# Start-up of the SSM kernel build: heads 0–7 as one group, heads 8–15 built before the barrier, events and residual loads moved

A Trainium2 kernel in Tile, reviewed for correctness before it was run.

## The reference

~~~python
import numpy as np
import jax
import jax.numpy as jnp
def _softmax(x, axis=-1):
    return jax.nn.softmax(x, axis=axis)
def _gelu(x):
    return jax.nn.gelu(x, approximate=True)
def _silu(x):
    return jax.nn.silu(x)
def _sigmoid(x):
    return jax.nn.sigmoid(x)
def _layernorm(x, axis=-1, eps=1e-05):
    m = jnp.mean(x, axis=axis, keepdims=True)
    v = jnp.var(x, axis=axis, keepdims=True)
    return (x - m) / jnp.sqrt(v + eps)
def _scatter_add(tgt, idx, src, axis=0):
    return tgt.at[idx].add(src)
def _segment_sum(src, seg, n):
    return jax.ops.segment_sum(src, seg, n)
kernel_name = 'mk_adaln_ffn_d1_seqx_r4_c95fc1'
def setup_inputs(seed: int=0):
    np.random.seed(seed)
    _w = jnp.asarray
    def _rec_inputs():
        import jax
        import jax.numpy as jnp
        _rk = jax.random.key(seed)
        x = -0.0003929 + 0.9999 * jax.random.normal(jax.random.fold_in(_rk, 1), (32, 64, 1024), jnp.float32)
        _lenS = 64 - jax.random.randint(jax.random.fold_in(_rk, 7), (32,), 0, max(1, 64 // 4) + 1, jnp.int32)
        _lenS2 = 64 - jax.random.randint(jax.random.fold_in(_rk, 8), (32,), 0, max(1, 64 // 4) + 1, jnp.int32)
        itok_B_8_3872 = jax.random.randint(jax.random.fold_in(_rk, 11), (32,), 8, 3873, jnp.int32)
        return (x, itok_B_8_3872)
    x, itok_B_8_3872 = _rec_inputs()
    def _L0_cond_setup():
        import math
        import jax, jax.numpy as jnp
        import numpy as np
        H, N, B, L = (64, 64, 16, 1024)
        DT_MIN, DT_MAX = (0.001, 0.1)
        def _get_kernel(log_dt, C, log_A_real, A_imag, length):
            Cc = C[..., 0] + 1j * C[..., 1]
            dt = jnp.exp(log_dt)
            A = -jnp.exp(log_A_real) + 1j * A_imag
            dtA = A * dt[:, None]
            P = dtA[:, :, None] * jnp.arange(length, dtype=jnp.float32)
            Cs = Cc * (jnp.exp(dtA) - 1.0) / A
            K = 2.0 * jnp.einsum('hn,hnl->hl', Cs, jnp.exp(P)).real
            return K
        key = jax.random.key(seed)
        ks = jax.random.split(key, 6)
        u = jax.random.normal(ks[0], (B, H, L), dtype=jnp.float32)
        length = jax.random.randint(ks[1], (B,), 0, L)
        log_dt = jax.random.uniform(ks[2], (H,), dtype=jnp.float32) * (math.log(DT_MAX) - math.log(DT_MIN)) + math.log(DT_MIN)
        C = jax.random.normal(ks[3], (H, N, 2), dtype=jnp.float32)
        log_A_real = jnp.log(0.5 * jnp.ones((H, N), dtype=jnp.float32))
        A_imag = math.pi * jnp.broadcast_to(jnp.arange(N, dtype=jnp.float32), (H, N))
        D = jax.random.normal(ks[4], (H,), dtype=jnp.float32)
        return {'u': u, 'length': length, 'log_dt': log_dt, 'C': C, 'log_A_real': log_A_real, 'A_imag': A_imag, 'D': D}
    _L0_cond_all = _L0_cond_setup()
    _L0_cond_in = {k: v for k, v in _L0_cond_all.items() if k in ('log_dt', 'C', 'log_A_real', 'A_imag', 'D')}
    del _L0_cond_all
    def _L0_ffn_setup():
        import jax, jax.numpy as jnp
        import numpy as np
        HIDDEN = 1024
        INTER = 2752
        GROUPSIZE = 128
        PACK = 8
        def dequant_gptq(qweight, scales, zeros, groupsize):
            K = qweight.shape[0] * PACK
            N = qweight.shape[1]
            k = jnp.arange(K)
            q = qweight[k // PACK, :] >> (k % PACK * 4)[:, None] & 15
            n = jnp.arange(N)
            z = zeros[:, n // PACK] >> (n % PACK * 4)[None, :] & 15
            s = scales.astype(jnp.float32)
            zp = (z.astype(jnp.float32) + 1.0) * s
            g = k // groupsize
            return q.astype(jnp.float32) * s[g] - zp[g]
        key = jax.random.key(seed)
        ks = jax.random.split(key, 11)
        imax = 2147483647
        G_h = HIDDEN // GROUPSIZE
        G_i = (INTER + GROUPSIZE - 1) // GROUPSIZE
        x = (jax.random.normal(ks[0], (2, 512, HIDDEN), dtype=jnp.float32) * 0.5).astype(jnp.float16)
        return {'x': x, 'gate_qweight': jax.random.randint(ks[1], (HIDDEN // PACK, INTER), 0, imax, dtype=jnp.int32), 'gate_scales': (jax.random.uniform(ks[2], (G_h, INTER), dtype=jnp.float32) * 0.01 + 0.001).astype(jnp.float16), 'gate_zeros': jax.random.randint(ks[3], (G_h, INTER // PACK), 0, imax, dtype=jnp.int32), 'up_qweight': jax.random.randint(ks[4], (HIDDEN // PACK, INTER), 0, imax, dtype=jnp.int32), 'up_scales': (jax.random.uniform(ks[5], (G_h, INTER), dtype=jnp.float32) * 0.01 + 0.001).astype(jnp.float16), 'up_zeros': jax.random.randint(ks[6], (G_h, INTER // PACK), 0, imax, dtype=jnp.int32), 'down_qweight': jax.random.randint(ks[7], (INTER // PACK, HIDDEN), 0, imax, dtype=jnp.int32), 'down_scales': (jax.random.uniform(ks[8], (G_i, HIDDEN), dtype=jnp.float32) * 0.01 + 0.001).astype(jnp.float16), 'down_zeros': jax.random.randint(ks[9], (G_i, HIDDEN // PACK), 0, imax, dtype=jnp.int32)}
    _L0_ffn_all = _L0_ffn_setup()
    _L0_ffn_in = {k: v for k, v in _L0_ffn_all.items() if k in ('gate_qweight', 'gate_scales', 'gate_zeros', 'up_qweight', 'up_scales', 'up_zeros', 'down_qweight', 'down_scales', 'down_zeros')}
    del _L0_ffn_all
    return {'x': x, 'itok_B_8_3872': itok_B_8_3872, 'L0_cond_log_dt': _L0_cond_in['log_dt'], 'L0_cond_C': _L0_cond_in['C'], 'L0_cond_log_A_real': _L0_cond_in['log_A_real'], 'L0_cond_A_imag': _L0_cond_in['A_imag'], 'L0_cond_D': _L0_cond_in['D'], 'L0_ffn_gate_qweight': _L0_ffn_in['gate_qweight'], 'L0_ffn_gate_scales': _L0_ffn_in['gate_scales'], 'L0_ffn_gate_zeros': _L0_ffn_in['gate_zeros'], 'L0_ffn_up_qweight': _L0_ffn_in['up_qweight'], 'L0_ffn_up_scales': _L0_ffn_in['up_scales'], 'L0_ffn_up_zeros': _L0_ffn_in['up_zeros'], 'L0_ffn_down_qweight': _L0_ffn_in['down_qweight'], 'L0_ffn_down_scales': _L0_ffn_in['down_scales'], 'L0_ffn_down_zeros': _L0_ffn_in['down_zeros']}
def reference(x, itok_B_8_3872, L0_cond_log_dt, L0_cond_C, L0_cond_log_A_real, L0_cond_A_imag, L0_cond_D, L0_ffn_gate_qweight, L0_ffn_gate_scales, L0_ffn_gate_zeros, L0_ffn_up_qweight, L0_ffn_up_scales, L0_ffn_up_zeros, L0_ffn_down_qweight, L0_ffn_down_scales, L0_ffn_down_zeros):
    import jax
    import jax.numpy as jnp
    def _L0_cond_ref(u, length, log_dt, C, log_A_real, A_imag, D):
        import math
        import jax, jax.numpy as jnp
        import numpy as np
        H, N, B, L = (64, 64, 16, 1024)
        DT_MIN, DT_MAX = (0.001, 0.1)
        def _get_kernel(log_dt, C, log_A_real, A_imag, length):
            Cc = C[..., 0] + 1j * C[..., 1]
            dt = jnp.exp(log_dt)
            A = -jnp.exp(log_A_real) + 1j * A_imag
            dtA = A * dt[:, None]
            P = dtA[:, :, None] * jnp.arange(length, dtype=jnp.float32)
            Cs = Cc * (jnp.exp(dtA) - 1.0) / A
            K = 2.0 * jnp.einsum('hn,hnl->hl', Cs, jnp.exp(P)).real
            return K
        Bq, Hq, Lq = u.shape
        mask = (jnp.arange(Lq) < length[:, None]).astype(u.dtype)
        u_m = u * mask[:, None, :]
        kernel = _get_kernel(log_dt, C, log_A_real, A_imag, Lq)
        n = 2 * Lq
        k_f = jnp.fft.rfft(kernel, n=n)
        u_f = jnp.fft.rfft(u_m, n=n)
        y = jnp.fft.irfft(u_f * k_f, n=n)[..., :Lq]
        y = y + u_m * D[:, None]
        return y * mask[:, None, :]
    def _L0_ffn_ref(x, gate_qweight, gate_scales, gate_zeros, up_qweight, up_scales, up_zeros, down_qweight, down_scales, down_zeros):
        import jax, jax.numpy as jnp
        import numpy as np
        HIDDEN = 1024
        INTER = 2752
        GROUPSIZE = 128
        PACK = 8
        def dequant_gptq(qweight, scales, zeros, groupsize):
            K = qweight.shape[0] * PACK
            N = qweight.shape[1]
            k = jnp.arange(K)
            q = qweight[k // PACK, :] >> (k % PACK * 4)[:, None] & 15
            n = jnp.arange(N)
            z = zeros[:, n // PACK] >> (n % PACK * 4)[None, :] & 15
            s = scales.astype(jnp.float32)
            zp = (z.astype(jnp.float32) + 1.0) * s
            g = k // groupsize
            return q.astype(jnp.float32) * s[g] - zp[g]
        B, S, H = x.shape
        x2 = x.reshape(-1, H).astype(jnp.float32)
        Wg = dequant_gptq(gate_qweight, gate_scales, gate_zeros, GROUPSIZE)
        Wu = dequant_gptq(up_qweight, up_scales, up_zeros, GROUPSIZE)
        Wd = dequant_gptq(down_qweight, down_scales, down_zeros, GROUPSIZE)
        gate = x2 @ Wg
        up = x2 @ Wu
        inter = gate * jax.nn.sigmoid(gate) * up
        out = (inter @ Wd).astype(jnp.float16)
        return out.reshape(B, S, H)
    x = x + _L0_ffn_ref(_L0_cond_ref(x, itok_B_8_3872, L0_cond_log_dt, L0_cond_C, L0_cond_log_A_real, L0_cond_A_imag, L0_cond_D), L0_ffn_gate_qweight, L0_ffn_gate_scales, L0_ffn_gate_zeros, L0_ffn_up_qweight, L0_ffn_up_scales, L0_ffn_up_zeros, L0_ffn_down_qweight, L0_ffn_down_scales, L0_ffn_down_zeros)
    return x
_drawn_inputs = setup_inputs
def setup_inputs(seed=0):
    import zlib
    import numpy as np
    out = dict(_drawn_inputs(seed))
    spreads = {'L0_cond_log_A_real': (-0.6931471824645996, 0.2)}
    factors = {}
    for name, (base, spread) in spreads.items():
        noise = np.random.default_rng([zlib.crc32(name.encode()), seed]).standard_normal(out[name].shape)
        drawn = base * np.exp(spread * noise) if base else spread * noise
        out[name] = jnp.asarray(drawn.astype(out[name].dtype))
    for name, factor in factors.items():
        out[name] = (out[name] * factor).astype(out[name].dtype)
    return out
~~~

## The kernel before

This version passed the check below.

Parts that the change does not touch are left out, as marked.

~~~python
from contextlib import ExitStack, nullcontext
import numpy as np
import concourse.bass as bass
import concourse.tile as tile
from concourse import mybir
from concourse._compat import with_exitstack
F32 = mybir.dt.float32
F16 = mybir.dt.float16
F8 = mybir.dt.float8e4
I32 = mybir.dt.int32
I8 = mybir.dt.int8
U8 = mybir.dt.uint8
U16 = mybir.dt.uint16
AF = mybir.ActivationFunctionType
ALU = mybir.AluOpType
SIZE = {F32: 4, I32: 4, F16: 2}
PSUM = bass.MemoryType.PSUM
DRAM = bass.MemoryType.DRAM
B, H, L, N = 32, 64, 1024, 64
INTER = 2752
GH, GI = 8, 22
NT = 43
NI = 21
PIECE, ZBYTES = 2048, 66560
DN_CUTS = [(0, 8), (8, 16), (16, 22)]
KSCALE = 64.0
PLACES = {("a", "pair"): 1, ("a", "single"): 2, ("b", "pair"): 3}
MAGIC = 12582912.0
RATES = {"first": (0.5, 4.6), "fill": (1.0, 0.8), "third": 0.5, "convs": 1.52}
HOP, MM, LANDING = 220.0, 215.7, 6000.0
LAG, HEAD_STARTS = 2, [4, 2, 1]
DVE_ROOM, ACT_ROOM = 1200.0, 1500.0
# ... lines 33 to 35 left out
TWO_PI = 6.283185307179586
EXPM1 = (0.00139338, 0.00836325, 0.04166646, 0.16666577, 0.5, 1.0)
def split_bits(v, *bits):
    parts = []
    for b in bits:
        e = np.floor(np.log2(abs(v)))
        q = 2.0 ** (e - b + 1)
        p = np.floor(v / q) * q
        parts.append(float(p))
        v -= p
    return parts + [float(np.float32(v))]
C1, C2, C3 = split_bits(TWO_PI, 8, 8)
NCONST = 109
def shape_constants():
# ... lines 50 to 59 left out
    return c
def head_coefficients(nc, side, co, temp, prm, sgn, h0, nh):
    t = lambda n=1: temp([128, n, nh], F32) if n > 1 else temp([128, nh], F32)
    ts, tt, stt = nc.vector.tensor_scalar, nc.vector.tensor_tensor, nc.vector.scalar_tensor_tensor
    gt, gs = side.tensor_tensor, side.tensor_scalar
    hs = slice(h0, h0 + nh)
    wide = lambda a: a.unsqueeze(1).to_broadcast([128, 2, nh])
    def expm1_parts(x):
        n = x.shape[1] if len(x.shape) == 3 else 1
# ... lines 69 to 85 left out
    aim, c2 = prm[:, 2, hs], prm[:, 3:5, hs]
    na, wh, wl = (co[k][:, hs] for k in ("na", "wh", "wl"))
    w, m = t(), t()
    stt(na, ea, -1.0, dt, ALU.mult, ALU.mult)
# ... lines 90 to 137 left out
    yield
    ab = co["ab"][:, :, hs]
    tt(wa, wa, wide(n0), ALU.mult)
    tt(wb, wb, wide(n1), ALU.mult)
# ... lines 142 to 144 left out
def decay_tables(nc, pool, co, cst, h0):
    xd = pool.tile([128, 8, 64], F32, name=f"xd{h0 // 8}", bufs=1, tag=f"xd{h0 // 8 % 4}")
    for h in range(8):
        nc.scalar.activation(xd[:, h, :], cst[:, 0:64], AF.Exp, scale=co["na"][:, h0 + h:h0 + h + 1])
    return xd
def decay_tables_wide(nc, pool, co, cst, h0, nh):
    xd = pool.tile([128, nh, 64], F32, name=f"xw{nh}")
    for h in range(0, nh, 8):
        nc.gpsimd.tensor_tensor(
            xd[:, h:h + 8], co["na"][:, h0 + h:h0 + h + 8].unsqueeze(2).to_broadcast([128, 8, 64]),
            cst[:, 0:64].unsqueeze(1).to_broadcast([128, 8, 64]), ALU.mult)
    yield
    nc.scalar.activation(xd, xd, AF.Exp)
    yield [xd[:, h:h + 8] for h in range(0, nh, 8)]
def phase_tables(nc, side, pool, co, cst, h0, nh):
    ts, tt, stt = nc.vector.tensor_scalar, nc.vector.tensor_tensor, nc.vector.scalar_tensor_tensor
    hs = slice(h0, h0 + nh)
    idx = cst[:, 0:64].unsqueeze(1).to_broadcast([128, nh, 64])
    per = lambda a, n: a[:, hs].unsqueeze(2).to_broadcast([128, nh, n])
    t = lambda name, n: pool.tile([128, nh, n], F32, name=name)
    off1, off2 = cst[:, 64:65], cst[:, 65:66]
    ph, pl = t("ph", 64), t("pl", 64)
    tt(ph, per(co["wh"], 64), idx, ALU.mult)
    yield
    side.tensor_tensor(pl, per(co["wl"], 64), idx, ALU.mult)
    r1, r2 = t("r1", 64), t("r2", 32)
    yield
# ... lines 172 to 185 left out
def kernel_factors(nc, pool, co, xd, s1, s2, h0, nh):
    tt, stt = nc.vector.tensor_tensor, nc.vector.scalar_tensor_tensor
    per = lambda a: a[:, h0:h0 + nh].unsqueeze(2).to_broadcast([128, nh, 32])
    t = lambda name: pool.tile([128, 8, 32], F32, name=name, bufs=2)[:, :nh, :]
    e1, e2 = t("e1t"), t("e2t")
    stt(e2, s1[:, :, :32], 1.0, xd[:, :, :32], ALU.subtract, ALU.mult)
    stt(e1, s1[:, :, 32:], 1.0, per(co["ab"][:, 0]), ALU.subtract, ALU.mult)
    yield
    stt(s2, s2, 1.0, per(co["ab"][:, 1]), ALU.subtract, ALU.mult)
    tt(e1, e1, s2, ALU.add)
    last = tt(e1, e1, xd[:, :, 32:], ALU.mult)
    return e1, e2, last
class Later:
    def __init__(self, make, *args):
# ... lines 200 to 206 left out
class ScratchPool:
    def __init__(self, take):
        self.take = take
    def tile(self, shape, dtype, name, bufs=None):
        return self.take(shape, dtype, name)
def every(gen):
    for _ in gen:
        pass
# ... lines 215 to 218 left out
class Core:
    def __init__(self, ctx, tc, io):
        self.tc, self.nc, self.io = tc, tc.nc, io
        pool = lambda name, **k: ctx.enter_context(tc.tile_pool(name=name, **k))
        self.keep = pool("keep", bufs=1)
        self.cv = pool("cv", bufs=2)
        self.fw = pool("fw", bufs=2)
        self.up_stack = ctx.enter_context(ExitStack())
        self.up = self.up_stack.enter_context(tc.tile_pool(name="up", bufs=4, side="right"))
        self.dram = pool("dram", bufs=1, space=DRAM)
        self.ps, self.ps_stack, self.ps_mode = {}, {}, {}
        for place in "ba":
# ... lines 231 to 235 left out
        self.kpad = self.dram.tile([H, 2, 1152], F16, name="kpad")
        self.xrp = None
        self.dm, self.known, self.ready = {}, set(), set()
        self.marks = {}
        self.sg, self.t0, self.us, self.raw = {}, {}, {}, {}
        self.passed, self.loaded, self.fac = {}, {}, {}
        keep = self.keep
        self.w = keep.tile([128, NI, 2, GH, 128], F8, name="w")
        self.wmix = keep.tile([128, GH, 128], F8, name="wmix")
        self.x = [[keep.tile([128, 8, 512], F16, name=f"x{k}{b}") for k in "hl"] for b in range(2)]
        self.ihl = keep.tile([128, 21, 2, 512], F16, name="ihl")
        self.ic = [keep.tile([128, 512], F16, name=f"ic{b}") for b in range(2)]
        self.spill = self.dram.tile([21, 128, 2, 512], F16, name="spill")
        self.zc = self.dram.tile([128, ZBYTES // 128], U8, name="zc")
    def banks(self, place, mode):
        if self.ps_mode.get(place) != mode:
            self.ps_stack[place].close()
            self.ps[place] = self.ps_stack[place].enter_context(self.tc.tile_pool(
# ... lines 254 to 261 left out
    def psum(self, name, place="a"):
        shape = [128, 2 if self.ps_mode[place] == "pair" else 1, 512]
        return self.ps[place].tile(shape, F32, name=name, tag=place)
    def pool_first(self, out, a, b, op):
        with self.tc.high_priority(offset=300):
            self.nc.gpsimd.tensor_tensor(out, a, b, op)
    def dve(self, ns, ready=0.0):
        self.td = max(self.td, ready) + ns
# ... lines 270 to 284 left out
    def scratch(self, tiles):
# ... lines 286 to 302 left out
        return take
    def after(self, key):
        return self.tc.issue_after(self.marks[key]) if key in self.marks else nullcontext()
    def mark(self, key, inst):
        self.marks[key] = inst.ins
    def load_params(self, take):
        nc, io = self.nc, self.io
        self.prm = take([128, 5, H], F32)
        nc.sync.dma_start(self.prm, io["prm"])
        self.cst = self.keep.tile([128, NCONST], F32, name="cst")
        nc.sync.dma_start(self.cst, io["cst"])
    def load_small(self):
        nc, io, take = self.nc, self.io, self.take
        self.lens = take([128, B], I32)
        nc.sync.dma_start(self.lens, io["lens"])
        self.sgu = take([128, NT, GH], F16)
        nc.sync.dma_start(self.sgu, io["sgu"])
        self.sdn = take([128, GH, GI], F16)
        nc.sync.dma_start(self.sdn, io["sdn"])
    def zero_points(self, take):
        nc = self.nc
        ts, stt = nc.vector.tensor_scalar, nc.vector.scalar_tensor_tensor
        raw = take([128, ZBYTES // 512], I32)
        nc.sync.dma_start(raw, self.io["zeros"])
        t = take([128, ZBYTES // 512], I32)
        lanes, out = raw.bitcast(U16), t.bitcast(U16)
        ts(out, lanes, 4, 0x0F00, ALU.logical_shift_right, ALU.bitwise_and)
        ts(lanes, lanes, 0x000F, None, ALU.bitwise_and)
        nc.vector.tensor_tensor(out, out, lanes, ALU.bitwise_or)
        ts(out, out, 0x3F3F, None, ALU.bitwise_xor)
        nc.sync.dma_start(self.zc, t.bitcast(U8))
    def masks(self):
        nc = self.nc
        lf = self.take([128, B], F32)
        nc.vector.tensor_copy(lf, self.lens)
        self.mask = self.keep.tile([128, 8, B], F32, name="mask")
        nc.vector.tensor_tensor(
            self.mask,
            self.cst[:, 68:76].unsqueeze(2).to_broadcast([128, 8, B]),
            lf.unsqueeze(1).to_broadcast([128, 8, B]),
            ALU.is_lt,
        )
        nc.vector.tensor_scalar(self.mask, self.mask, 1.0 / KSCALE, None, ALU.mult)
    def scale_ratios(self, s16, nt, g, name, last_factor):
        nc, keep = self.nc, self.keep
        ratio = keep.tile([128, nt, g - 1], F32, name=name + "r")
        last = keep.tile([128, nt], F32, name=name + "l")
        s, z = self.take([128, nt, g], F32), self.take([128, nt, g], F32)
        with self.after("act"):
            nc.scalar.copy(s, s16)
        for t0, t1, p0, p1, f in last_factor:
            nc.scalar.mul(last[p0:p1, t0:t1], s[p0:p1, t0:t1, g - 1], f)
        nc.vector.tensor_scalar(z, s, 0.0, 2.0 ** -60, ALU.is_equal, ALU.mult)
        nc.vector.tensor_tensor(s, s, z, ALU.add)
        for t0 in range(0, nt, 11):
            t1 = min(nt, t0 + 11)
            nc.vector.reciprocal(z[:, t0:t1], s[:, t0:t1])
        nc.vector.tensor_tensor(ratio, s[:, :, : g - 1], z[:, :, 1:], ALU.mult)
        return ratio, last
    def make_kernel(self, pool, h0, nh, place):
        nc = self.nc
        e1, e2 = self.fac[h0]
        q = self.psum("kq", place)[:32, 0, :32 * nh].rearrange("p (h n) -> p h n", n=32)
        nc.tensor.matmul(q, self.cst[0:1, 76:108], self.dm[h0 // 16][:, h0 % 16:h0 % 16 + nh], start=True, stop=False, skip_group_check=True)
        for h in range(nh):
            nc.tensor.matmul(q[:, h, :], e1[:, h, :], e2[:, h, :], start=False, stop=(h == nh - 1),
                             skip_group_check=True)
        kb = pool.tile([32, 2, 8, 32], F16, name="kb", bufs=2)[:, :, :nh, :]
        self.mark("act", nc.scalar.activation(kb[:, 0], q, AF.Copy, scale=KSCALE))
        self.mark(("kb", h0), nc.vector.scalar_tensor_tensor(kb[:, 1], q, KSCALE, kb[:, 0], ALU.mult, ALU.subtract))
        for k in range(2):
            (nc.scalar if h0 < 24 else nc.sync).dma_start(
                self.kpad[h0:h0 + nh, k, 128:].rearrange("h (a b) -> a h b", b=32), kb[:, k])
        self.known.update(range(h0, h0 + nh))
    def taps(self, pool, h0):
        if h0 // 16 not in self.dm:
            dm = pool.tile([1, 16, 32], F32, name="dm") if h0 >= 32 else self.take([1, 16, 32], F32)
            self.nc.sync.dma_start(dm, self.io["dpad"][:, h0:h0 + 16, :])
            self.dm[h0 // 16] = dm
    def tables(self, pool, h0, nh, key=None):
        held = h0 >= 24
        steps = phase_tables(self.nc, self.nc.vector, pool, self.co, self.cst, h0, nh)
        while True:
            try:
                with self.after("dve" if held else key), self.after("act" if held else None):
                    next(steps)
            except StopIteration as done:
                self.tab, sq_op = done.value[:2], done.value[2]
                self.mark(("r", h0), done.value[3])
                break
            self.dve(800)
            yield
        self.mark(("sq", h0), sq_op)
        self.act(5000)
        yield
        yield from self.pause(5000)
    def factors(self, pool, h0, nh, xd):
        steps = kernel_factors(self.nc, pool, self.co, xd, *self.tab, h0, nh)
        while True:
            try:
                with self.after("dve" if h0 >= 24 else None):
                    next(steps)
            except StopIteration as done:
                self.fac[h0] = done.value[:2]
                self.mark(("e", h0), done.value[2])
                break
            self.dve(800)
            yield
        self.dve(800)
        yield
    def decays(self, take, starts):
        steps = decay_tables_wide(self.nc, ScratchPool(take), self.co, self.cst, starts[0], 8 * len(starts))
        next(steps)
        for _ in range(4):
            yield
        with self.after("act"):
            xds = next(steps)
        self.act(2000 * len(xds))
# ... lines 421 to 423 left out
    def conv_fetch(self, k):
        self.raw[k] = [self.take([128, 32 * B], d) for d in (F32, F16, F16)]
        self.us[k] = [r.rearrange("p (c h b) -> p c h b", h=4, b=B) for r in self.raw[k]]
        self.nc.sync.dma_start(self.raw[k][0], self.io["xF"][k])
    def conv_split(self, k, act, dve):
        u, uh, ul = self.us[k]
        with self.after(act):
            self.nc.scalar.copy(uh, u)
        with self.after(dve):
            self.nc.vector.tensor_tensor(ul, u, uh, ALU.subtract)
        self.us[k] = uh, ul
    def conv_load(self, h0):
        nc = self.nc
        u = self.cv.tile([128, 8, 4, B], F32, name="u", bufs=1)
        self.mark("sp", nc.sync.dma_start(u.rearrange("p c h b -> p (c h b)"), self.io["xF"][h0 // 4]))
        uh = self.cv.tile([128, 8, 4, B], F16, name="uh")
        ul = self.cv.tile([128, 8, 4, B], F16, name="ul")
        with self.after("act"):
            nc.scalar.copy(uh, u)
        self.act(1000)
        with self.after("dve"):
            nc.vector.tensor_tensor(ul, u, uh, ALU.subtract)
        self.dve(1200)
        return uh, ul
    def toeplitz(self, h):
        halves = lambda t: t.rearrange("p (k l) -> p k l", k=2)
        if h < 8 or h == 15:
            j = h % 15
            t0 = halves(self.w[:, 5 + 2 * j:7 + 2 * j].rearrange("p i k g w -> p (i k g w)").bitcast(F16))
        elif 11 <= h < 15:
            t0 = halves(self.raw[h - 11][0].bitcast(F16))
        elif 19 <= h < 22:
            t0 = halves(self.raw[h - 18][0].bitcast(F16))
        else:
            t0 = self.cv.tile([128, 2, L], F16, name="t0", bufs=3)
        load = self.nc.sync.dma_start(
            t0, bass.AP(self.kpad.tensor, self.kpad.offset + h * 2304 + 1, ap=[[1, 128], [1152, 2], [1, L]])
        )
        self.mark("sp", load)
        return t0
    def conv_head(self, hh):
        nc = self.nc
# ... lines 466 to 469 left out
        for k in range(hh, hh + (16 if hh < 16 else 6 if hh < 32 else 3)):
            if k not in self.t0 and (k // 16 == hh // 16 or hh >= 32) and k in self.known:
                self.t0[k] = self.toeplitz(k)
        uh, ul = self.us[hh // 4]
        t0 = self.t0[hh]
        if h % 2 == 0:
            self.cq = self.psum("cq")[:, 0].rearrange("p (c h b) -> p c h b", h=2, b=B)
        q = self.cq
        for d in range(8):
            self.pe(40 * (8 - d))
            for k, (lw, uu) in enumerate(((0, uh), (0, ul), (1, uh))):
                nc.tensor.matmul(
                    q[:, d:, h % 2, :], t0[:, lw, 128 * d:128 * d + 128], uu[:, 0:8 - d, h % 4, :],
                    start=(d == 0 and k == 0 and h % 2 == 0), stop=(d == 7 and k == 2 and h % 2 == 1),
                    skip_group_check=True,
                )
            yield
        if h % 2 == 1:
            ts = slice(32 * (h - 1), 32 * (h + 1))
            y = self.cv.tile([128, 8, 2, B], F32, name="y", bufs=2)
            yv = y.rearrange("p g h b -> p g (h b)")
            xh, xl = self.x[hh // 16 % 2]
            with self.tc.high_priority(offset=100), nullcontext():
                masked = nc.vector.tensor_tensor(y, q, self.mask.unsqueeze(2).to_broadcast([128, 8, 2, B]), ALU.mult)
                self.mark(("y", hh), masked)
                self.mark("dve", masked)
                self.mark("act", nc.scalar.copy(xh[:, :, ts], yv))
                split = nc.vector if h == 15 else nc.gpsimd
                split.tensor_tensor(xl[:, :, ts], yv, xh[:, :, ts], ALU.subtract)
            self.act(570, self.dve(680, self.tp + HOP) + HOP)
# ... lines 500 to 502 left out
    def unpack(self, dst, src, z0, key, act=False):
# ... lines 504 to 506 left out
        z = self.up.tile([128, PIECE], U8, name="z")[:, :n]
        with self.after("sp"):
            nc.sync.dma_start(raw, bass.AP(src.tensor, src.offset, ap=[[src.ap[0][0], 64], [0, 2], [1, n]]))
            self.mark("sp", nc.sync.dma_start(z, bass.AP(self.zc.tensor, self.zc.offset + z0, ap=[[0, 128], [1, n]])))
        due = self.tp + LANDING
        yield
        yield from self.pause(due - self.tp)
        with self.after("dve"):
            nc.vector.tensor_scalar(dst.bitcast(U16), dst.bitcast(U16), self.cst[:, 67:68].bitcast(I32), 0x0F0F,
                                    ALU.logical_shift_right, ALU.bitwise_and)
        self.dve(250 + n / 8)
        cuts = list(range(0, n, 1024)) + [n]
        for a, b in zip(cuts, cuts[1:]):
            lanes = dst[:, a:b].bitcast(I32)
            nc.gpsimd.tensor_tensor(lanes, lanes, z[:, a:b].bitcast(I32), ALU.add)
        yield
        yield from self.pause(2800)
        for a, b in zip(cuts, cuts[1:]):
            if act:
                with self.after("act"):
                    nc.scalar.activation(dst[:, a:b], raw[:, a:b], AF.Identity, bias=self.cst[:, 108:109], saturate=False)
            else:
                with self.after("dve"):
                    nc.vector.tensor_scalar(dst[:, a:b], raw[:, a:b], -64.0, None, ALU.add, saturate=False)
                self.dve(250 + (b - a) / 2)
# ... lines 532 to 549 left out
    def products(self, i, b, v):
# ... lines 551 to 553 left out
        else:
            hl = self.fw.tile([128, 2, 512], F16, name="spill", bufs=1)
# ... lines 556 to 558 left out
        if b == 1:
            nc.gpsimd.dma_start(self.spill[i], hl)
    def rescale_two(self, q, cols):
        if self.on_dve(1240, 1180):
# ... lines 563 to 576 left out
    def gu_one(self, i, b, place):
# ... lines 578 to 591 left out
        sg = self.fw.tile([128, 2, 512], F32, name="sg", tag="sg", bufs=2)[:, 0]
        nc.scalar.activation(sg, q[:, 0], AF.Silu, scale=self.lgu[:, i:i + 1])
        sg_end = self.act(580, self.tp + HOP)
        v = self.fw.tile([128, 2, 512], F32, name="v", bufs=1)[:, 0]
        nc.vector.scalar_tensor_tensor(v, q[:, 1], self.lgu[:, NI + i:NI + i + 1], sg, ALU.mult, ALU.mult)
        self.bank_free[place].append(self.dve(660, sg_end + HOP) + HOP)
        self.products(i, b, v)
        yield
    def gu_pair(self, ct, place):
# ... lines 601 to 614 left out
        if ct < 21:
            sg = self.fw.tile([128, 2, 512], F32, name="sg", tag="sg", bufs=2)
            nc.scalar.activation(sg, q, AF.Silu, scale=last)
            self.bank_free[place].append(self.act(1130, self.tp + HOP) + HOP)
            self.sg[ct] = sg
        elif ct < 42:
            v = self.fw.tile([128, 2, 512], F32, name="v", bufs=1)
            nc.vector.scalar_tensor_tensor(v, q, last, self.sg.pop(ct - 21), ALU.mult, ALU.mult)
            self.bank_free[place].append(self.dve(1280, self.tp + HOP) + HOP)
            for b in range(2):
                self.products(ct - 21, b, v[:, b])
        else:
            sg = self.fw.tile([128, 2, 512], F32, name="sg", tag="sg", bufs=2)
            v = self.fw.tile([128, 2, 512], F32, name="v", bufs=1)
            lo, hi = slice(0, 64), slice(64, 128)
            nc.scalar.activation(sg[hi], q[lo], AF.Silu, scale=last[lo])
            nc.vector.scalar_tensor_tensor(v[hi], q[hi], last[hi], sg[hi], ALU.mult, ALU.mult)
            self.bank_free[place].append(self.dve(1280, self.act(1130, self.tp + HOP) + HOP) + HOP)
            self.act(1040, self.td + HOP)
            self.dve(1000, self.ta + HOP)
# ... lines 635 to 638 left out
    def dn_pair(self, k, blk, place):
# ... lines 640 to 655 left out
                if g < 21:
                    nc.tensor.matmul(qs[j], lw, self.ihl[:, g, 0], start=(g == 0), stop=False, skip_group_check=True)
                    nc.tensor.matmul(qs[j], lw, self.ihl[:, g, 1], start=False, stop=False, skip_group_check=True)
                    if apart:
                        ready[j] = self.rescale_bank(qs[j], self.rdn[:, 2 * k + j, g:g + 1])
                else:
                    nc.tensor.matmul(qs[j], lw, self.ic[blk % 2], start=False, stop=True, skip_group_check=True)
            if g < 21:
                if not apart:
                    ready = [self.rescale_two(q, self.rdn[:, 2 * k:2 * k + 2, g:g + 1])] * 2
                self.passed[blk, g] = self.passed.get((blk, g), 0) + 1
                if blk % 2 == 0 and self.passed[blk, g] == 4:
                    nc.scalar.dma_start(self.ihl[:, g], self.spill[g])
                    self.loaded[blk + 1, g] = True
                yield
        if blk == 3:
            xr = self.res[k]
        else:
            if self.xrp is None:
                self.need(*(("dn", j, part) for j in range(4) for part in range(3)))
                self.up_stack.close()
                self.xrp = self.up_stack.enter_context(self.tc.tile_pool(name="xrp", bufs=2, side="right"))
            xr = self.residual(self.xrp, 2 * k, blk)
        take = self.last_o if blk == 3 else lambda shape, dt: self.fw.tile(shape, dt, name="o", bufs=2)
        o = take([128, 2, 512], F16)
        if not apart and self.on_dve(1240, 1380):
            nc.vector.tensor_tensor(o, q, self.ldn[:, 2 * k:2 * k + 2].unsqueeze(2).to_broadcast([128, 2, 512]), ALU.mult)
            free = self.dve(1240, self.tp + HOP)
        else:
            for j in range(2):
                nc.scalar.activation(o[:, j], qs[j], AF.Copy, scale=self.ldn[:, 2 * k + j:2 * k + j + 1])
                free = self.act(690, self.tp + HOP)
        for j in range(2):
            n = 2 * k + j
            (nc.vector if j == 1 else nc.gpsimd).tensor_tensor(xr[:, j], xr[:, j], o[:, j], ALU.add)
            if blk < 3:
                store = nc.gpsimd
            else:
                store = nc.scalar if apart and j == 1 else nc.sync
            store.dma_start(self.io["out"][128 * n:128 * n + 128, 512 * blk:512 * blk + 512], xr[:, j])
        self.dve(1000)
        self.bank_free[place].append(free + HOP)
        yield
    def residual(self, pool, n0, blk):
        rows, cols = slice(128 * n0, 128 * n0 + 256), slice(512 * blk, 512 * blk + 512)
        xr = pool([128, 2, 512], F32) if callable(pool) else pool.tile([128, 2, 512], F32, name="xr")
        self.nc.sync.dma_start(
            xr, self.io["xT"].rearrange("l h b -> l (h b)")[rows, cols].rearrange("(k p) t -> p k t", p=128))
        return xr
def roll(c, items, sides, wide):
    items, active = list(items), []
    used = {"a": 0, "b": 0}
    stage, credit, starts = 0, {}, list(HEAD_STARTS)
    def place(s):
        if used["b"] < PLACES["b", "pair"]:
            return "b"
        if s in wide and used["a"] == 0:
            return "a"
        return None
    def begin():
        nonlocal stage
        where = place(items[0][0]) if items else None
        if where is None:
            return None
        s, make = items.pop(0)
        if s != stage:
            c.forced = True
            for side, _, must in sides.get(stage, ()):
                for _ in side if must else ():
                    pass
            stage, c.forced = s, False
        if where == "a":
            c.banks("a", "single" if s == 7 else "pair")
        used[where] += 1
        active.append([s, make(where), where, 0, 0 if s < 7 or where == "a" else starts.pop(0)])
        return active[-1]
    recent = []
    def round_of():
        if items:
            return list(active)
        resting = recent[-2:] if len(active) > 2 else recent[-1:]
        return [min((a for a in active if a not in resting or len(active) == 1), key=lambda a: a[3] - a[4])]
    while items or active:
        begin()
        for a in round_of():
            recent.append(a)
            a[3] += 1
            try:
                next(a[1])
            except StopIteration:
                active.remove(a)
                used[a[2]] -= 1
                new = begin()
# ... lines 749 to 751 left out
            now = min([o[0] for o in active] + [stage])
            if now not in wide and used["a"] == 0:
                c.banks("a", "single")
            for side, rate, paced in sides.get(now, ()):
                credit[side] = min(credit.get(side, 0.0) + rate, 2.0 if paced is None else 99.0)
                while credit[side] >= 1 and (paced is not None or c.room()):
                    credit[side] -= 1
                    next(side, None)
@with_exitstack
def tile_ssm_ffn(ctx, tc, io):
    nc = tc.nc
    c = Core(ctx, tc, io)
    keep = c.keep
    def drain(gens):
        for u, ahead in zip(gens, gens[2:] + [None, None]):
            for n, _ in enumerate(u):
                if n == 1 and ahead is not None:
                    next(ahead)
                yield
    unpacks = [c.unpack_gu(i) for i in (*range(NI - 1), NI, NI - 1)] + [Later(c.unpack_dn, k, part) for part in range(3) for k in range(4)]
    unpack_it = c.unpacking = drain(unpacks)
    c.take = c.scratch([c.ihl])
    kg_stack = ExitStack()
    kg = kg_stack.enter_context(tc.tile_pool(name="kg", bufs=1))
    take = c.scratch(c.x[1])
    c.load_params(take)
    zero = take([H, 2, 128], F16)
    nc.gpsimd.memset(zero, 0.0)
    warm = take([128, 1], F32)
    nc.vector.memset(warm, 0.0)
    nc.scalar.activation(warm, warm, AF.Exp)
    co = c.co = {k: keep.tile([128, H], F32, name=k) for k in ("wh", "wl", "na")}
    co["ab"] = keep.tile([128, 2, H], F32, name="ab")
    steps = head_coefficients(nc, nc.vector, co, take, c.prm, c.cst[:, 66:67], 0, 32)
    section(steps)
    c.taps(kg, 0)
    c.zero_points(take)
    c.load_small()
    for k in range(2):
        c.conv_fetch(k)
    nc.sync.dma_start(c.kpad[:, :, 0:128], zero)
    next(unpacks[0])
    next(unpacks[1])
    for k in range(2, 4):
        c.conv_fetch(k)
    c.taps(kg, 16)
    xd = [decay_tables(nc, kg, co, c.cst, 0)]
    section(steps)
    section(steps)
    tables = ScratchPool(take)
    def busy(h0, n):
        e1, e2 = (e.rearrange("p h n -> p (h n)") for e in c.fac[h0])
        for _ in range(n):
            nc.tensor.matmul(c.psum("wq", "b")[:, 0, :128], e1, e2, start=True, stop=True)
    for h0, fillers in ((0, 8), (4, 2)):
        every(c.tables(tables, h0, 4, ("e", 0)))
        if h0 == 0:
            with c.after(("sq", 0)):
                xd.append(decay_tables(nc, kg, co, c.cst, 8))
        every(c.factors(kg, h0, 4, xd[0][:, h0:h0 + 4]))
        c.make_kernel(kg, h0, 4, "b")
        for h in range(h0, h0 + 4):
            c.t0[h] = c.toeplitz(h)
        busy(h0, fillers)
    c.conv_split(0, ("sq", 4), ("e", 4))
    every(c.tables(kg, 8, 8, ("r", 4)))
    c.conv_split(1, ("sq", 4), ("r", 8))
    every(c.factors(kg, 8, 8, xd[1]))
    with c.after(("e", 8)):
        c.masks()
    tc.no_sync_barrier()
    def group_24():
        yield from c.tables(kg, 24, 8)
        yield from c.factors(kg, 24, 8, xd[3])
        while c.forced:
            yield
        c.make_kernel(kg, 24, 8, "a")
        yield
        kg_stack.close()
        wdp = ctx.enter_context(tc.tile_pool(name="wdp", bufs=1))
        c.wd = [wdp.tile([128, GI, 256], F8, name=f"wd{k}") for k in range(4)]
        yield
    group_it = group_24()
    def ratios_gu():
        c.rgu, c.lgu = c.scale_ratios(c.sgu, NT, GH, "gu", [
            (0, 21, 0, 128, 1.0), (21, 42, 0, 128, 0.0625), (42, 43, 0, 64, 1.0), (42, 43, 64, 128, 0.0625)])
    def ratios_dn():
        c.rdn, c.ldn = c.scale_ratios(c.sdn, GH, GI, "dn", [(0, 8, 0, 128, 16.0)])
    def kernel_8():
        c.make_kernel(kg, 8, 8, "b")
        for k in (2, 3):
            c.conv_split(k, "act", ("kb", 8))
        with c.after("act"):
            xd.extend(decay_tables(nc, kg, co, c.cst, h0) for h0 in (16, 24))
        steps = c.tables(kg, 16, 8)
        next(steps)
        next(steps)
        with c.after(("kb", 8)):
            every(steps)
        every(c.factors(kg, 16, 8, xd[2]))
    def load_16():
        c.us[4] = c.conv_load(16)
    events = {23: kernel_8, 63: lambda: busy(4, 6), 72: ratios_gu, 87: load_16, 66: lambda: c.make_kernel(kg, 16, 8, "b")}
    for i, _ in enumerate(c.conv(0)):
        if i in events:
            with c.after("dve" if i == 72 else None):
                events[i]()
        if i in (32, 40, 48, 56, 64, 72, 104, 116, 124):
            next(unpack_it)
        if i in (80, 86, 92, 98, 104, 110):
            next(group_it)
    def second():
        with c.after("dve"):
            ratios_dn()
        for h in range(16, 22):
            c.t0[h] = c.toeplitz(h)
        for h in range(16, 32):
            forced, c.forced = c.forced, True
            while h >= 22 and 24 not in c.known:
                next(group_it)
            c.forced = forced
            yield from c.conv_head(h)
    def third():
        tiles = [c.cv.tile([128, 2, L], F16, name="t0", bufs=3) for _ in range(3)]
        small = [c.cv.tile([128, 8, 4, B], F16, name=k) for k in ("uh", "ul", "uh", "ul")]
        take = c.scratch(tiles[:2])
        c.prm = take([128, 5, H], F32)
        nc.sync.dma_start(c.prm, io["prm"])
        for _ in range(4):
            yield
        coefficients = head_coefficients(nc, nc.vector, co, take, c.prm, c.cst[:, 66:67], 32, 32)
        while True:
            with c.after("dve"), c.after("act"):
                if next(coefficients, "end") == "end":
                    break
            c.dve(1000)
            yield
        yield from c.decays(c.scratch(tiles[2:]), (32, 40))
        c.small = ScratchPool(c.scratch(small))
        c.taps(c.small, 32)
        for h0 in (32, 40):
            yield from c.tables(ScratchPool(c.scratch(tiles[:2])), h0, 8)
            yield from c.factors(c.small, h0, 8, c.xds[h0])
    third_it = third()
    def kernel_item(h0):
        def make(where):
            c.forced = True
            while h0 not in c.fac:
                next(third_it)
            c.forced = False
            c.make_kernel(c.small, h0, 8, where)
            yield
            if h0 == 40:
                c.us[8] = c.conv_load(32)
                for h in range(32, 35):
                    c.t0[h] = c.toeplitz(h)
        return make
    def fourth():
# ... lines 910 to 912 left out
        for h0 in (48, 56):
            small = ScratchPool(c.scratch([first[:, 6:8], second[:, 7:8]]))
            yield from c.tables(ScratchPool(c.scratch([second[:, :7]])), h0, 8)
            yield from c.factors(small, h0, 8, c.xds[h0])
            yield from c.pause(c.td - c.tp + HOP)
            c.make_kernel(small, h0, 8, "a")
            yield
    fourth_it = fourth()
# ... lines 921 to 942 left out
    def one(s, b):
        return [(s, lambda where, i=i: c.gu_one(i, b, where)) for i in range(4)]
    def pairs(s, i0):
        order = [ct for i in range(i0, 20) for ct in (i, 21 + i)] + [42, 20, 41]
        chains = [(s, lambda where, ct=ct: c.gu_pair(ct, where)) for ct in order]
        if s == 2:
            for at, h0 in ((33, 40), (29, 32)):
                chains.insert(at, (s, kernel_item(h0)))
        return chains
    def down(s, blk):
        return [(s, lambda where, k=k: c.dn_pair(k, blk, where)) for k in range(4)]
    items = one(0, 0) + one(1, 1) + pairs(2, 4) + down(3, 0) + down(4, 1) + pairs(5, 0) + down(6, 2) + down(7, 3)
    c.td, c.ta = min(c.td, c.tp), min(c.ta, c.tp)
    c.forced = False
    roll(c, items, sides, (1, 2, 5, 6, 7))
def layout(x, itok_B_8_3872, L0_cond_log_dt, L0_cond_C, L0_cond_log_A_real, L0_cond_A_imag, L0_cond_D,
           L0_ffn_gate_qweight, L0_ffn_gate_scales, L0_ffn_gate_zeros, L0_ffn_up_qweight, L0_ffn_up_scales,
           L0_ffn_up_zeros, L0_ffn_down_qweight, L0_ffn_down_scales, L0_ffn_down_zeros):
    A = np.asarray
    xt = A(x).transpose(2, 1, 0)
    C = A(L0_cond_C)
# ... lines 964 to 981 left out
    io = {
        "xT": xt,
        "xF": xt.reshape(8, 128, 16, 4 * B)[:, ::-1].transpose(2, 1, 0, 3).reshape(16, 128, 32 * B),
        "prm": np.concatenate([prm, prm], 0),
        "cst": shape_constants(),
        "dpad": dpad,
        "lens": np.broadcast_to(A(itok_B_8_3872)[None, :], (128, B)),
# ... lines 989 to 996 left out
def kernel(**inputs):
# ... lines 998 to 1001 left out
    io = {k: nc.dram_tensor(k, v.shape, mybir.dt.from_np(v.dtype), kind="ExternalInput").ap()
          for k, v in arrays.items()}
    io["out"] = nc.dram_tensor("out", (L, H * B), F32, kind="ExternalOutput").ap()
    with tile.TileContext(nc) as tc:
        tile_ssm_ffn(tc, io)
    r = run_bass_kernel_spmd(nc, [arrays], core_ids=[0])
# ... lines 1008 to 1010 left out
~~~

## The change

The change shortens the start-up by building the convolution kernels of heads 0–7 in one group of eight instead of two groups of four. The kernel for heads 8–15 is built before the barrier, so the first convolution no longer waits for it in mid-stream. The tables for heads 16–23 and the remaining input splits move to an earlier event, ordered behind the new `("kh", 8)` mark. Residual loads of the first three down blocks move from the sync queue to the GpSimd queue.

~~~diff
--- before.py
+++ after.py
@@ -368,8 +368,9 @@
             nc.tensor.matmul(q[:, h, :], e1[:, h, :], e2[:, h, :], start=False, stop=(h == nh - 1),
                              skip_group_check=True)
         kb = pool.tile([32, 2, 8, 32], F16, name="kb", bufs=2)[:, :, :nh, :]
         self.mark("act", nc.scalar.activation(kb[:, 0], q, AF.Copy, scale=KSCALE))
+        self.marks["kh", h0] = self.marks["act"]
         self.mark(("kb", h0), nc.vector.scalar_tensor_tensor(kb[:, 1], q, KSCALE, kb[:, 0], ALU.mult, ALU.subtract))
         for k in range(2):
             (nc.scalar if h0 < 24 else nc.sync).dma_start(
                 self.kpad[h0:h0 + nh, k, 128:].rearrange("h (a b) -> a h b", b=32), kb[:, k])
@@ -698,9 +699,9 @@
         yield
     def residual(self, pool, n0, blk):
         rows, cols = slice(128 * n0, 128 * n0 + 256), slice(512 * blk, 512 * blk + 512)
         xr = pool([128, 2, 512], F32) if callable(pool) else pool.tile([128, 2, 512], F32, name="xr")
-        self.nc.sync.dma_start(
+        (self.nc.sync if callable(pool) else self.nc.gpsimd).dma_start(
             xr, self.io["xT"].rearrange("l h b -> l (h b)")[rows, cols].rearrange("(k p) t -> p k t", p=128))
         return xr
 def roll(c, items, sides, wide):
     items, active = list(items), []
@@ -794,30 +795,28 @@
     next(unpacks[1])
     for k in range(2, 4):
         c.conv_fetch(k)
     c.taps(kg, 16)
-    xd = [decay_tables(nc, kg, co, c.cst, 0)]
+    xd = [decay_tables(nc, kg, co, c.cst, h0) for h0 in (0, 8)]
     section(steps)
     section(steps)
     tables = ScratchPool(take)
     def busy(h0, n):
-        e1, e2 = (e.rearrange("p h n -> p (h n)") for e in c.fac[h0])
+        e1, e2 = (e[:, :4].rearrange("p h n -> p (h n)") for e in c.fac[h0])
         for _ in range(n):
             nc.tensor.matmul(c.psum("wq", "b")[:, 0, :128], e1, e2, start=True, stop=True)
-    for h0, fillers in ((0, 8), (4, 2)):
-        every(c.tables(tables, h0, 4, ("e", 0)))
-        if h0 == 0:
-            with c.after(("sq", 0)):
-                xd.append(decay_tables(nc, kg, co, c.cst, 8))
-        every(c.factors(kg, h0, 4, xd[0][:, h0:h0 + 4]))
-        c.make_kernel(kg, h0, 4, "b")
-        for h in range(h0, h0 + 4):
-            c.t0[h] = c.toeplitz(h)
-        busy(h0, fillers)
-    c.conv_split(0, ("sq", 4), ("e", 4))
-    every(c.tables(kg, 8, 8, ("r", 4)))
-    c.conv_split(1, ("sq", 4), ("r", 8))
+    every(c.tables(tables, 0, 8))
+    every(c.factors(kg, 0, 8, xd[0]))
+    c.make_kernel(kg, 0, 8, "b")
+    for h in range(8):
+        c.t0[h] = c.toeplitz(h)
+    busy(0, 8)
+    c.conv_split(0, ("sq", 0), ("r", 8))
+    every(c.tables(kg, 8, 8, ("r", 0)))
     every(c.factors(kg, 8, 8, xd[1]))
+    c.make_kernel(kg, 8, 8, "b")
+    busy(0, 2)
+    c.conv_split(1, ("sq", 8), ("e", 8))
     with c.after(("e", 8)):
         c.masks()
     tc.no_sync_barrier()
     def group_24():
@@ -836,13 +835,12 @@
         c.rgu, c.lgu = c.scale_ratios(c.sgu, NT, GH, "gu", [
             (0, 21, 0, 128, 1.0), (21, 42, 0, 128, 0.0625), (42, 43, 0, 64, 1.0), (42, 43, 64, 128, 0.0625)])
     def ratios_dn():
         c.rdn, c.ldn = c.scale_ratios(c.sdn, GH, GI, "dn", [(0, 8, 0, 128, 16.0)])
-    def kernel_8():
-        c.make_kernel(kg, 8, 8, "b")
+    def tables_16():
         for k in (2, 3):
-            c.conv_split(k, "act", ("kb", 8))
-        with c.after("act"):
+            c.conv_split(k, ("kh", 8), ("kb", 8))
+        with c.after(("kh", 8)):
             xd.extend(decay_tables(nc, kg, co, c.cst, h0) for h0 in (16, 24))
         steps = c.tables(kg, 16, 8)
         next(steps)
         next(steps)
@@ -850,9 +848,9 @@
             every(steps)
         every(c.factors(kg, 16, 8, xd[2]))
     def load_16():
         c.us[4] = c.conv_load(16)
-    events = {23: kernel_8, 63: lambda: busy(4, 6), 72: ratios_gu, 87: load_16, 66: lambda: c.make_kernel(kg, 16, 8, "b")}
+    events = {7: tables_16, 72: ratios_gu, 87: load_16, 62: lambda: c.make_kernel(kg, 16, 8, "b")}
     for i, _ in enumerate(c.conv(0)):
         if i in events:
             with c.after("dve" if i == 72 else None):
                 events[i]()
~~~

## The check

The check is the build for the chip, then a run in the instruction-level simulator with its race detector on. The run must end, and the outputs must be finite and agree with the reference within bounds. The ways it can end:

A. it passes
B. a data race: two accesses to the same memory (SBUF, PSUM or DRAM) that nothing orders, a PSUM bank conflict among them
C. a semaphore race: a wait that different increments can meet, or an increment or clear that is not ordered with a wait and can change what the wait sees
D. deadlock or hang: instructions wait on each other for ever, whether the build finds the cycle, the simulator stops, or the run times out
E. NaN or inf turns up in an output or on the way
F. wrong values: finite, but they differ from the reference by more than the check allows
G. a read of memory that was never written or still holds another tile's data, or an access out of bounds
H. the build refuses the kernel: no space, an operand or instruction that the hardware rules do not allow, or a check of the builder such as low-precision accumulation
I. the chip stops the program with an error

## The review, before the run

**Scratch space, safe.** `phase_tables` takes `ph`, `pl`, `r1` and `r2`. Two calls at four heads took 2 × 3584 bytes, and one call at eight heads takes 7168 bytes. `fourth()` fits the same set into `second[:, :7]`, so no larger hidden tile is likely. Fragmentation over the two 8 KiB halves of `c.x[1]` is a small risk.

**Pool slots, safe.** `e1t`, `e2t` and `kb` have two buffers in `kg`. Groups 0, 8, 16 and 24 now alternate over them. `busy(0, 2)` reads `fac[0]` before group 16 takes that slot, and `busy(4, 6)` is gone.

**`busy` shapes, safe.** `e[:, :4]` gives [128, 128] operands, as before.

**Order marks.** `conv_split(0, ("sq", 0), ("r", 8))` runs before `("r", 8)` is marked, so `after` returns `nullcontext()`. That loses a scheduling hint, not a data dependency. `("kh", 8)` is set before `tables_16` uses it. Each mark refers to an earlier instruction, so no cycle appears.

**PSUM, safe.** `make_kernel(kg, 8, 8, "b")` uses 256 columns of one bank, as it did before. The opening matmul with `start=True` covers all of them.

**Residual on GpSimd, safe.** It is a plain F32 load with no cast. With two `xr` buffers, the load waits for stores placed earlier in the same queue.

**Least trusted: `conv_head` and `toeplitz`.** `make_kernel` ends with `self.known.update(range(h0, h0 + nh))`. Formerly only 0–7 were known when `conv(0)` began. Heads 8–15 became known at event 23, by which time heads 0–2 had been emitted at eight yields each. Now all of 0–15 are known at the start.

At `hh = 0` the loop `for k in range(hh, hh + (16 if hh < 16 ...` therefore calls `toeplitz(8)` to `toeplitz(15)` before the first matmul of head 0. Two sets of storage are still live at that point:

- `toeplitz(15)` uses `j = h % 15 = 0`, so it writes `self.w[:, 5:7]`. That region holds head 0's Toeplitz. Tile honours program order: load 0, load 15, then head 0's reads. Head 0 is convolved with head 15's kernel.
- `toeplitz(13)` and `toeplitz(14)` write `self.raw[2][0]` and `self.raw[3][0]`. Those hold the fp32 inputs of heads 8–15, which `conv_split(2)` and `conv_split(3)` read only at event 7. The old `kernel_8` split them before the next `conv_head` could issue those loads.
- `toeplitz(11)` and `toeplitz(12)` are safe, because splits 0 and 1 come before the barrier.

The visible loop has no other gate, and the four hidden lines above it would have to add one. The tracker sees an ordinary write followed by a read, so neither the race detector nor the deadlock check has anything to report.

**What the overwritten inputs look like.** `conv_split(2)` reads fp16 pairs as fp32. The upper fp16 of a pair supplies the fp32 exponent, 8·e5 plus its top three mantissa bits. Any fp16 of magnitude 7.5 or more in the upper half becomes at least about 2^16.

The kernel is scaled by `KSCALE = 64` and its first tap includes D, which is drawn from a unit normal. That tap is very likely above 7.5 for heads 13 and 14, and it falls in the upper half on every second partition. A tap of 45 reads as about 2^33.

`nc.scalar.copy(uh, u)` writes fp16, whose maximum is 65504, so `uh` becomes inf. `ul = u - uh` becomes −inf, and the matmuls mix inf, −inf and products with the zero padding. The result is NaN for heads 8–15, carried through the FFN to the output. If the fp16 write clamps instead, the result is finite and badly wrong.

**Fix to consider.** Cap the look-ahead so that 11–15 are not loaded until head 0 and the splits are emitted, or run all four splits before `conv(0)` and delay head 15.

Chances: A 6%, B 3%, C 1%, D 4%, E 57%, F 25%, G 2%, H 2%, I 0%.

Forecast: E

## The result

The version produced NaN or inf.

~~~text
NonfiniteError: ihl_82 has 640 nonfinite elements, 0.48828125%
~~~

## The repair

A later version passed the same check. Against the failing version:

~~~diff
--- before.py
+++ after.py
@@ -804,23 +804,21 @@
         e1, e2 = (e[:, :4].rearrange("p h n -> p (h n)") for e in c.fac[h0])
         for _ in range(n):
             nc.tensor.matmul(c.psum("wq", "b")[:, 0, :128], e1, e2, start=True, stop=True)
     every(c.tables(tables, 0, 8))
     every(c.factors(kg, 0, 8, xd[0]))
     c.make_kernel(kg, 0, 8, "b")
     for h in range(8):
         c.t0[h] = c.toeplitz(h)
     busy(0, 8)
+    every(c.tables(kg, 8, 8, ("e", 0)))
     c.conv_split(0, ("sq", 0), ("r", 8))
-    every(c.tables(kg, 8, 8, ("r", 0)))
     every(c.factors(kg, 8, 8, xd[1]))
-    c.make_kernel(kg, 8, 8, "b")
-    busy(0, 2)
     c.conv_split(1, ("sq", 8), ("e", 8))
     with c.after(("e", 8)):
         c.masks()
     tc.no_sync_barrier()
     def group_24():
         yield from c.tables(kg, 24, 8)
         yield from c.factors(kg, 24, 8, xd[3])
         while c.forced:
             yield
@@ -830,32 +828,33 @@
         wdp = ctx.enter_context(tc.tile_pool(name="wdp", bufs=1))
         c.wd = [wdp.tile([128, GI, 256], F8, name=f"wd{k}") for k in range(4)]
         yield
     group_it = group_24()
     def ratios_gu():
         c.rgu, c.lgu = c.scale_ratios(c.sgu, NT, GH, "gu", [
             (0, 21, 0, 128, 1.0), (21, 42, 0, 128, 0.0625), (42, 43, 0, 64, 1.0), (42, 43, 64, 128, 0.0625)])
     def ratios_dn():
         c.rdn, c.ldn = c.scale_ratios(c.sdn, GH, GI, "dn", [(0, 8, 0, 128, 16.0)])
-    def tables_16():
+    def kernel_8():
+        c.make_kernel(kg, 8, 8, "b")
         for k in (2, 3):
             c.conv_split(k, ("kh", 8), ("kb", 8))
         with c.after(("kh", 8)):
             xd.extend(decay_tables(nc, kg, co, c.cst, h0) for h0 in (16, 24))
         steps = c.tables(kg, 16, 8)
         next(steps)
         next(steps)
         with c.after(("kb", 8)):
             every(steps)
         every(c.factors(kg, 16, 8, xd[2]))
     def load_16():
         c.us[4] = c.conv_load(16)
-    events = {7: tables_16, 72: ratios_gu, 87: load_16, 62: lambda: c.make_kernel(kg, 16, 8, "b")}
+    events = {7: kernel_8, 72: ratios_gu, 87: load_16, 62: lambda: c.make_kernel(kg, 16, 8, "b")}
     for i, _ in enumerate(c.conv(0)):
         if i in events:
             with c.after("dve" if i == 72 else None):
                 events[i]()
         if i in (32, 40, 48, 56, 64, 72, 104, 116, 124):
             next(unpack_it)
         if i in (80, 86, 92, 98, 104, 110):
             next(group_it)
     def second():
~~~

## Which parts matter

Each of these was run through the same check:

- the repair without its part at lines 813 to 817 (from `c.conv_split(0, ("sq", 0), ("r", 8))`) of the failing version: produced NaN or inf, as before

## Why

The fault is the moved call `c.make_kernel(kg, 8, 8, "b")`, now before the barrier. Its last line, `self.known.update(range(h0, h0 + nh))`, also opens the look-ahead in `conv_head`.

When `conv(0)` starts, heads 0–15 are all known. At `hh = 0` the visible loop covers k = 0 to 15. Heads 0–7 already have a `t0`, so it issues `toeplitz(8)` to `toeplitz(15)` before head 0's first matmul and first yield.

`toeplitz` places heads 11–14 in `self.raw[h - 11][0].bitcast(F16)`. Heads 13 and 14 therefore overwrite `raw[2][0]` and `raw[3][0]`, the fp32 inputs of heads 8–15. Those are read only by `conv_split(2)` and `conv_split(3)` inside `tables_16`, which runs at event 7. In code order the Toeplitz loads come first, so the dependency tracking faithfully makes the splits read them. The accesses are ordered, and it is the same tile under a bitcast, so neither the race check nor the stale-tile check has anything to report.

`nc.scalar.copy(uh, u)` then reads pairs of fp16 kernel values as fp32. The upper fp16 supplies the exponent. A magnitude of 7.5 is e5 = 17 with top mantissa bits 7, so the fp32 exponent is 8·17 + 7 = 143, which is 2^16. That exceeds fp16's 65504, so by this reading `uh` becomes inf in the simulator.

The message fits. 640 elements at 0.48828125% means an access of 131072 elements, which is [128, 1024], the size of one `raw` tile. `c.take = c.scratch([c.ihl])` explains the name `ihl`.

Tap m lies at l = 127 + m − p, so for m up to 896 it occurs once in each of the 128 partitions of the high part. It is the upper half of a pair in 64 of them. 640 = 10 × 64 would fit ten scaled taps of about 7.5 or more in one head.

The same look-ahead also loads head 15 into `self.w[:, 5:7]`, since 15 % 15 = 0, over head 0's Toeplitz before its matmuls. That would give finite wrong values; no run isolates it.

The repair removes the early `make_kernel` and puts it back as the first line of `kernel_8` at event 7. The eighth yield comes after head 0's matmuls for d = 7. Splits 2 and 3 follow inside the same event. Only the next `conv_head` can issue loads 8–15, so both overwrites again come after their readers. This cures the fault.

The run that kept the failing version's text at lines 813 to 817 still produced NaN or inf, even with the second `make_kernel` in `kernel_8`. So that part is needed, and adding the call at event 7 is not enough by itself.

The part also drops `busy(0, 2)`, moves the tables call ahead of `conv_split(0, ...)` and changes its key to `("e", 0)`. By the code these are filler and scheduling hints. No run separates them. The call in `kernel_8` is needed so that heads 8–15 are built at all; the repair without it was not run. The residual queue, `busy`'s slice, the group of eight and the event moved from 66 to 62 are left as they are by the repair, which passes, so by themselves they do not cause the failure.

Not settled: which instruction raised the message, and whether head 13 or 14 supplied the taps. A [128, 2, 512] slice of `ihl` has the same size, though the multiple of 64 favours `uh`.

## On a chip

It would do harm on a chip. By the code, the order of loads and splits is fixed at build time, so heads 8–15 would be convolved with kernel bytes in place of inputs, and head 0 with head 15's kernel. Whether the fp16 write there gives inf or clamps is not shown, but the output is wrong either way.

## The review in hindsight

The review forecast E and named the cause. The deciding step was to follow the side effect of the moved call: "Now all of 0–15 are known at the start." It then checked the `self.w` and `self.raw[h - 11]` branches of `toeplitz` against readers not yet emitted. That closed heads 11 and 12 as safe and left 13, 14 and 15.

There is one slip and one gap. "A tap of 45 reads as about 2^33" drops the top mantissa bits from the exponent. 45 has e5 = 20 and top bits 3, so the exponent is 163 and the value is about 2^36. The threshold of 7.5 was right, so the conclusion stands.

The review also leaned on the first tap with D alone. The count of 640 fits ten taps, not one.

## What to carry to other kernels

When a build step is moved earlier, list every flag or set it updates and find who polls it. Here `known` opened a look-ahead that reused buffers. For each buffer lent to another use through a bitcast, check in code order that its last reader is emitted before the load that overwrites it. Dependency tracking keeps the written order and will not object. A non-finite count can be tested by arithmetic: the total gives the size of the access, which more than one buffer may share, and the factors of the count can hint at the layout of the bad data.
